# A change to a kernel

A Trainium2 kernel in raw Bass. Each change is traced through the code before it is run; then its result is given, and at the end why.

## The inputs

From the reference program:

~~~python
kernel_name = 'mk_seq_postln_d1_jaxref_r4_0f82a4'
~~~

The reference program's inputs, by name, type and shape:

~~~text
L0_attn_x: float32 [16, 512, 256]
L0_attn_w_q: float32 [256, 256]
L0_attn_w_k: float32 [256, 256]
L0_attn_w_v: float32 [256, 256]
L0_attn_w_o: float32 [256, 256]
L0_ffn_W_base: float32 [256, 256]
L0_ffn_b_base: float32 [256]
L0_ffn_W_enc: float32 [8, 256, 64]
L0_ffn_b_enc: float32 [8, 64]
L0_ffn_W_dec: float32 [8, 64, 256]
L0_ffn_b_dec: float32 [8, 256]
L0_ffn_W_down: float32 [8, 256, 64]
L0_ffn_b_down: float32 [8, 64]
L0_ffn_W_up: float32 [8, 64, 256]
L0_ffn_b_up: float32 [8, 256]
L0_ffn_connected_idx: int32 [8]
~~~

## The kernel

This version passes the check below. Parts that the changes do not touch are left out, as marked.

~~~python
from contextlib import ExitStack
import numpy as np
import concourse.bass as bass
from concourse import mybir
ACT = mybir.ActivationFunctionType
ALU = mybir.AluOpType
AX_X = mybir.AxisListType.X
F32 = mybir.dt.float32
F32R = mybir.dt.float32r
BF16 = mybir.dt.bfloat16
I32 = mybir.dt.int32
P = 128
B, S, E = 16, 512, 256
H, HD = 16, 16
N, HE, R = 8, 64, 64
TT = S // P
EC = E // P
HC = P // HD
SLOTS = 16
GROUP = 4
KPARTS = ("hi", "hi", "mid", "hi", "lo", "mid")
QPARTS = ("hi", "mid", "hi", "lo", "hi", "mid")
PART = {"hi": 0, "mid": 1, "lo": 2}
STACK = len(KPARTS) * HD
MROWS = 2
BLOCKS = N * HE // P
GW = E + 1 + P
EPS = 1e-5
WAYS = 2
LAGS = 5
STACK_INC = 16 * 2 * len(KPARTS)
def nth(b, per, k):
    return b * per + (k + 1)
def build(nc, x, xT, wqT, wkT, wvT, woT, W_base, b_base, encT, b_enc, W_dec, decT, b_dec, b_decT,
          W_down, b_down, W_up, b_up, cidx, cosT, sinT, ident, iota, halves, out):
    with ExitStack() as ctx:
        def sb(name, shape, dt=F32):
            return ctx.enter_context(nc.sbuf_tensor(name, shape, dt))
        def psum(name, shape):
            return ctx.enter_context(nc.psum_tensor(name, shape, F32))
        def sem(name):
            return ctx.enter_context(nc.semaphore(name))
# ... lines 43 to 52 left out
        iot = sb("iot", [1, 2, N])
# ... lines 54 to 58 left out
        cidf = sb("cidf", [1, N])
# ... lines 60 to 84 left out
        lm = sb("lm", [1, 4])
        cand = sb("cand", [1, 4, N])
        idx = sb("idx", [1, 1], I32)
# ... lines 88 to 92 left out
        res2 = sb("res2", [P, TT, E])
# ... lines 94 to 102 left out
        ps_c = psum("ps_c", [P, S])
# ... lines 104 to 111 left out
        xt_in = sem("xt_in")
# ... lines 113 to 128 left out
        stat_mm = sem("stat_mm")
        loss_mm = sem("loss_mm")
        down_mm = sem("down_mm")
        fin_mm = sem("fin_mm")
# ... lines 133 to 137 left out
        stat_rd = sem("stat_rd")
        pick_st = sem("pick_st")
        mid_st = sem("mid_st")
        ylo_st = sem("ylo_st")
# ... lines 142 to 150 left out
        xhi_st = sem("xhi_st")
# ... lines 152 to 156 left out
        xlo_st = sem("xlo_st")
# ... lines 158 to 166 left out
        pr_tmp = pr[:, :, :, :].rearrange("p u j s -> p (u j s)")
        decT_tmp = pr_tmp[:, 0:EC * S].rearrange("p (c n) -> p c n", c=EC)
        wenc_tmp = pr_tmp[:, EC * S:2 * EC * S].rearrange("p (c n) -> p c n", c=EC)
        wo_tmp = pr_tmp[:, 2 * EC * S:2 * EC * S + EC * E].rearrange("p (c n) -> p c n", c=EC)
        wbase_tmp, wq_tmp, wk_tmp = (
            pr_tmp[:, 2 * EC * S + k * EC * E:2 * EC * S + (k + 1) * EC * E].rearrange(
                "p (c n) -> p c n", c=EC) for k in (1, 2, 3))
        wv_tmp = x1[:, 0:EC, 0:E]
        junk = res1[:, :, :].rearrange("p t e -> p (t e)")
        xraw = res2[:, :, :].rearrange("p (c t) e -> p c (t e)", c=EC)
        benc_tmp = midT[0:1, :]
        bdec_row = oT[0:1, :, :].rearrange("p g s -> p (g s)").rearrange("p (n e) -> p n e", n=N)
        bpart_tmp = res1[0:1, 0, :]
        bleft_tmp = res1[0:1, 2:4, :].rearrange("p t e -> p (t e)")
        def exists(b):
            return not isinstance(b, int) or 0 <= b < B
        def tok(t):
            return slice(P * t, P * (t + 1))
        def run(eng, step, setup=()):
            first, last = LAGS, B - 1
            for it in range(first):
                step(it, it % WAYS)
                if it < len(setup):
                    setup[it]()
            with eng.Fori(first, last - WAYS + 1, WAYS) as it:
                nc.disable_value_cache = True
                for w in range(WAYS):
                    eng.get_value_cache().barrier()
                    step(it + w if w else it, (first + w) % WAYS)
            nc.disable_value_cache = False
            for it in range(last, B + LAGS - 1):
                step(it, it % WAYS)
        block = ctx.enter_context(nc.Block())
        @block.sync
        def _(sp):
            n = [0]
            def wait(sem, value):
                sp.wait_ge(sem, value)
                if not isinstance(value, int):
                    sp.sem_inc(sp_passed, 1)
            def const(dst, src):
                sp.dma_start(dst, src).then_inc(const_in, 16)
                n[0] += 1
            def by_chunk(w):
                return w.rearrange("(c p) n -> p c n", p=P)
            def load_x(b):
                sp.dma_start(xraw, by_chunk(xT[b])).then_inc(xt_in, 16)
# ... lines 214 to 222 left out
            const(wenc_tmp, by_chunk(encT))
            const(iot[0:1, :, :], iota)
            const(half[:, :], halves)
            const(bdecT[:, :, :], by_chunk(b_decT))
# ... lines 227 to 233 left out
            const(wup[R + 1:R + 2, :], b_base)
            const(cand[0:1, 3, :].bitcast(I32), cidx)
            assert n[0] == CONSTS, n[0]
            def stack_chunk(b, par, c):
                wait(split, nth(b, 4, 2 * c + 1))
                if exists(b - 2):
                    wait(s_mm, nth(b - 2, 64, 32 * c + 31))
                for t in range(len(KPARTS)):
                    rows = slice(HD * t, HD * (t + 1))
                    heads = slice(HC * c, HC * (c + 1))
                    sp.dma_start(qs[rows, par, heads, :], parts[:, 0, PART[QPARTS[t]], :]
                                 ).then_inc(stack_in[c], 16)
                    sp.dma_start(ks[rows, par, heads, :], parts[:, 1, PART[KPARTS[t]], :]
                                 ).then_inc(stack_in[c], 16)
            def max_rows(b, par, c):
                wait(mt_st, nth(b, 4, 2 * c + 1))
                if exists(b - 2):
                    wait(s_mm, nth(b - 2, 64, 32 * c + 31))
                for k in range(MROWS):
                    sp.dma_start(qs[STACK + k:STACK + k + 1, par, HC * c:HC * (c + 1), :],
                                 mneg[:, k, :]).then_inc(mrow_in[c], 16)
            def store(b, j):
                wait(out_rd, nth(b, 4, 2 * j + 1))
                sp.dma_start(out[b].rearrange("(t p) e -> p t e", p=P)[:, 2 * j:2 * j + 2, :],
                             res2[:, 2 * j:2 * j + 2, :]).then_inc(out_st[j], 16)
            def adapter(b):
                wait(pick_st, nth(b, 7, 6))
                a = sp.value_load(idx[0:1, 0:1], min_val=0, max_val=N - 1)
                if exists(b - 1):
                    wait(fin_mm, nth(b - 1, 2, 1))
# ... lines 264 to 271 left out
            def step(it, par):
                b0, b1, b2, b3, b4 = it, it - 1, it - 2, it - 3, it - 4
                for s in range(SLOTS):
                    if s == 0 and exists(b3):
                        if exists(b3 - 1):
                            wait(x1_st, nth(b3 - 1, 4, 3))
                            wait(stat_rd, nth(b3 - 1, 4, 3))
                        sp.dma_start(res1[:, :, :], x[b3].rearrange("(t p) e -> p t e", p=P)
                                     ).then_inc(xres_in, 16)
                    if s == 1 and exists(b4):
                        adapter(b4)
                    if s == 4 and exists(b2):
                        max_rows(b2, par, 1)
                    if s == 5 and exists(b0):
                        stack_chunk(b0, par, 0)
                    if s == 10 and exists(b1):
                        max_rows(b1, 1 - par, 0)
                    if s in (11, 12) and exists(b4):
                        store(b4, s - 11)
                    if s == 13 and exists(b0) and exists(b0 + 1):
                        if exists(b4):
                            for j in range(2):
                                wait(out_st[j], 16 * (b4 + 1))
                        elif exists(b3):
                            wait(yt_mm, nth(b3, 2, 1))
                        elif it:
                            wait(xlo_st, nth(b0, 2, 1))
                        load_x(b0 + 1)
                    if s == 14 and exists(b0):
                        stack_chunk(b0, par, 1)
            run(sp, step)
            for j in range(2):
                wait(out_st[j], 16 * B)
        @block.gpsimd
        def _(pool):
            nc.gpsimd.memset(vs[:, :, :, :, HD:HD + 1], 1.0).then_inc(setup_pool, 1)
            pool.wait_ge(setup_pool, 1)
            nc.gpsimd.memset(mhalf[:, :], -0.5).then_inc(setup_pool, 1)
            pool.wait_ge(setup_pool, 2)
            nc.gpsimd.memset(wdn2[:, :, :, :].bitcast(F32), 0.0).then_inc(setup_pool, 1)
            pool.wait_ge(setup_pool, 3)
            def split_down(b):
                pool.wait_ge(adapter_in, 64 * (b + 1))
                if exists(b - 1):
                    pool.wait_ge(down_mm, nth(b - 1, 1, 0))
                    pool.wait_ge(wdn_st, nth(b - 1, 2, 1))
                if not isinstance(b, int):
                    pool.sem_inc(pool_passed, 1)
                nc.gpsimd.tensor_copy(wdn2[:, HI, :, 0:R], wdn[:, :, :]).then_inc(wdn_st, 1)
                pool.wait_ge(wdn_st, nth(b, 2, 0))
                nc.gpsimd.tensor_tensor(wdn2[:, LO, :, 0:R], wdn[:, :, :],
                                        wdn2[:, HI, :, 0:R].bitcast(F32),
                                        ALU.subtract).then_inc(wdn_st, 1)
            def inv_std(b, j, var, ve, rstd, done):
                pool.wait_ge(var, nth(b, 8, 4 * j + 3))
                nc.gpsimd.tensor_tensor(rstd[:, 2 * j:2 * j + 2], ve[:, 2 * j:2 * j + 2],
                                        mhalf[:, :], ALU.pow).then_inc(done, 1)
            def normalise(b, j, rready, res, mv, rstd, dst, done):
                pool.wait_ge(rready, nth(b, 2, j))
                if not isinstance(b, int):
                    pool.sem_inc(pool_passed, 1)
                for t in (2 * j, 2 * j + 1):
                    nc.gpsimd.tensor_scalar(dst[:, t, 0:E], res[:, t, :], mv[:, t, 0:1],
                                            rstd[:, t:t + 1], ALU.subtract,
                                            ALU.mult).then_inc(done, 1)
            def low_x(b, par):
                for c in range(EC):
                    pool.wait_ge(xhi_st, nth(b, 2, c))
                    nc.gpsimd.tensor_tensor(xt[:, par, LO, c, :], xraw[:, c, :],
                                            xt[:, par, HI, c, :].bitcast(F32),
                                            ALU.subtract).then_inc(xlo_st, 1)
            def rotate(b, n):
                pool.wait_ge(rope_rd, nth(b, 4, n))
                for k, (src, turn) in enumerate(((rope, cos), (rem, sin))):
                    nc.gpsimd.tensor_tensor(src[:, :], src[:, :], turn[:, :],
                                            ALU.mult).then_inc(rope_mul, 1)
                    pool.wait_ge(rope_mul, nth(b, 8, 2 * n + k))
                nc.gpsimd.tensor_tensor(rope[:, :], rope[:, :], rem[:, :],
                                        ALU.add).then_inc(rope_st, 1)
            def remainder(b, n):
                pool.wait_ge(hi_st, nth(b, 4, n))
                nc.gpsimd.tensor_tensor(rem[:, :], rope[:, :], parts[:, n % 2, 0, :],
                                        ALU.subtract).then_inc(rem_st, 1)
            def low_part(b, n):
                pool.wait_ge(mid_part_st, nth(b, 4, n))
                nc.gpsimd.tensor_tensor(parts[:, n % 2, 2, :], rem[:, :], parts[:, n % 2, 1, :],
                                        ALU.subtract).then_inc(split, 1)
            def step(it, par):
                b0, b3, b4 = it, it - 3, it - 4
                for s in range(SLOTS):
                    if s == 3 and exists(b4):
                        split_down(b4)
                    if s in (6, 7) and exists(b3):
                        j = s - 6
                        inv_std(b3, j, ln1_st, ve1, rstd1, rstd1_st)
                        if exists(b3 - 1):
                            pool.wait_ge(stat_mm, nth(b3 - 1, 4, 3))
                            pool.wait_ge(res2_st, nth(b3 - 1, 2, j))
                        normalise(b3, j, rstd1_st, res1, mv1, rstd1, x1, x1_st)
                    if s in (10, 11) and exists(b4):
                        j = s - 10
                        inv_std(b4, j, ln2_st, ve2, rstd2, rstd2_st)
                        normalise(b4, j, rstd2_st, res2, mv2, rstd2, res2, out_rd)
                    if s - 2 in ROTATE and exists(b0):
                        low_part(b0, ROTATE.index(s - 2))
                    if s - 1 in ROTATE and exists(b0):
                        remainder(b0, ROTATE.index(s - 1))
                    if s in ROTATE and exists(b0):
                        rotate(b0, ROTATE.index(s))
                    if s == SPLIT_X and exists(b0) and exists(b0 + 1):
                        low_x(b0 + 1, 1 - par)
            low_x(0, 0)
            pool.wait_ge(first_in, 16 * 4)
            run(pool, step)
        @block.scalar
        def _(act):
            def copy(dst, src, **kw):
                return nc.scalar.activation(dst, src, ACT.Copy, **kw)
            def exp(b, par, s, j):
                k = 4 * s + j
                act.wait_ge(s_mm, nth(b, 64, k))
                if s >= 2:
                    act.wait_ge(pv_mm, nth(b, 16, s - 2))
                elif exists(b - 1):
                    act.wait_ge(pv_mm, nth(b - 1, 16, 14 + s))
                nc.scalar.activation(pr[:, s % 2, j, :], ps_s[:, k % 2, :], ACT.Exp,
                                     scale=float(HD) ** -0.5).then_inc(exp_st, 1)
            def store_o(b, g):
                act.wait_ge(pv_mm, nth(b, 16, 4 * g + 3))
                if exists(b - 1):
                    act.wait_ge(ot_mm, nth(b - 1, 4, 3))
                copy(oT[:, g, :], ps_o[:, :]).then_inc(o_st, 1)
            def store_v(b, par, j):
                act.wait_ge(v_mm, nth(b, 2, j))
                if exists(b - 2):
                    act.wait_ge(pv_mm, nth(b - 2, 16, 15))
                copy(vs[:, par, 2 * j:2 * j + 2, :, 0:HD],
                     ps_a[:, :].rearrange("p (t h d) -> p t h d", t=2, h=H)).then_inc(v_st, 1)
            def store_yt(b, j):
                act.wait_ge(yt_mm, nth(b, 2, j))
                if exists(b - 1):
                    act.wait_ge(wo_mm, nth(b - 1, 2, 1))
                copy(yT[:, HI, :, 2 * P * j:2 * P * (j + 1)],
                     ps_a[:, :].rearrange("p (c s) -> p c s", c=EC)).then_inc(yt_st, 1)
            def store_x1t(b, j):
                act.wait_ge(x1t_mm, nth(b, 2, j))
                if exists(b - 1):
                    act.wait_ge(fin_mm, nth(b - 1, 2, 1))
                for c in range(EC):
                    copy(x1T[:, HI, c, 2 * P * j:2 * P * (j + 1)], ps_c[:, 2 * P * c:2 * P * (c + 1)],
                         accum_out=xsum[:, c, j:j + 1]).then_inc(x1t_st, 1)
            def store_h(b, t, bank):
                act.wait_ge(enc_mm, nth(b, 4, t))
                if exists(b - 1):
                    act.wait_ge(stat_mm, nth(b - 1, 4, 3))
                nc.scalar.activation(hh[:, t, :], bank[:, :], ACT.Relu).then_inc(h_st, 1)
            def high_x(b, par):
                act.wait_ge(xt_in, 16 * (b + 1))
                if exists(b - 2):
                    act.wait_ge(v_mm, nth(b - 2, 2, 1))
                for c in range(EC):
                    copy(xt[:, par, HI, c, :], xraw[:, c, :]).then_inc(xhi_st, 1)
            def store_qk(b, n):
                act.wait_ge(qk_mm, nth(b, 4, n))
                if n or exists(b - 1):
                    act.wait_ge(split, nth(b, 4, n - 1))
                copy(rope[:, :], ps_a[:, :])
                copy(rem[0:64, :], ps_a[64:P, :])
                copy(rem[64:P, :], ps_a[0:64, :]).then_inc(rope_rd, 1)
            def high_part(b, n):
                act.wait_ge(rope_st, nth(b, 4, n))
                if n >= 2:
                    act.wait_ge(stack_in[0], STACK_INC * (b + 1))
                elif exists(b - 1):
                    act.wait_ge(stack_in[1], STACK_INC * b)
                copy(parts[:, n % 2, 0, :], rope[:, :]).then_inc(hi_st, 1)
            def middle_part(b, n):
                act.wait_ge(rem_st, nth(b, 4, n))
                copy(parts[:, n % 2, 1, :], rem[:, :]).then_inc(mid_part_st, 1)
            def step(it, par):
                b0, b1, b2, b3 = it, it - 1, it - 2, it - 3
                for s in range(SLOTS):
                    if exists(b2):
                        exp(b2, par, s, 0)
                    if exists(b3):
                        if s == 8:
                            store_x1t(b3, 0)
                        if s in (9, 10, 11, 12):
                            store_h(b3, s - 9, ps_c if s == 11 else ps_b)
                    if exists(b2):
                        exp(b2, par, s, 1)
                    if s == 4 and exists(b3):
                        store_yt(b3, 0)
                    if s in (10, 11) and exists(b1):
                        store_v(b1, 1 - par, s - 10)
                    if s in ROTATE and exists(b0):
                        store_qk(b0, ROTATE.index(s))
                    if exists(b2):
                        exp(b2, par, s, 2)
                    if s in (4, 8, 12) and exists(b2):
                        store_o(b2, s // 4 - 1)
                    if exists(b2):
                        exp(b2, par, s, 3)
                    if s == 0 and exists(b3):
                        store_o(b3, 3)
                    if s == 5 and exists(b3):
                        store_yt(b3, 1)
                    if s == 9 and exists(b3):
                        store_x1t(b3, 1)
                    if s - 1 in ROTATE and exists(b0):
                        high_part(b0, ROTATE.index(s - 1))
                    if s - 2 in ROTATE and exists(b0):
                        middle_part(b0, ROTATE.index(s - 2))
                    if s == SPLIT_X and exists(b0) and exists(b0 + 1):
                        high_x(b0 + 1, 1 - par)
            def setup_over():
                act.wait_ge(setup_dve, SETUP_DVE)
                act.wait_ge(setup_pool, 3)
            high_x(0, 0)
            run(act, step, (lambda: None, setup_over))
        @block.vector
        def _(dve):
            n = [0]
            def setup(ins):
                ins.then_inc(setup_dve, 1)
                n[0] += 1
            def seen():
                dve.wait_ge(setup_dve, n[0])
            def split_weight(w, raw):
                setup(nc.vector.tensor_copy(w[:, HI, :, :], raw))
                seen()
                setup(nc.vector.tensor_tensor(w[:, LO, :, :], raw, w[:, HI, :, :].bitcast(F32),
                                              ALU.subtract))
# ... lines 505 to 530 left out
            seen()
            setup(nc.vector.tensor_scalar(wstat[:, :, 0:E], wdec_tmp, -2.0, None, ALU.mult))
            for m in range(BLOCKS):
                setup(nc.vector.tensor_tensor_reduce(junk[:, 0:E], wdec_tmp[:, m, :],
                                                     bdec_tmp[:, m, :], 2.0, 0.0, ALU.mult,
                                                     ALU.add, wstat[:, m, E:E + 1]))
                seen()
            for a in range(N):
                setup(nc.vector.tensor_tensor_reduce(junk[0:1, 0:E], bdec_row[:, a, :],
                                                     bdec_row[:, a, :], float(S), 0.0, ALU.mult,
                                                     ALU.add, bnorm[0:1, a:a + 1]))
                seen()
            setup(nc.vector.tensor_scalar(bdecT[:, :, :], bdecT[:, :, :], -2.0, None, ALU.mult))
            setup(nc.vector.tensor_copy(cidf[:, :], cand[0:1, 3, :].bitcast(I32)))
            dve.wait_ge(setup_pe, 1)
            for k in range(2):
# ... lines 547 to 552 left out
            def maximum(b, par, s, t):
                k = 4 * s + t
                dve.wait_ge(m_mm, nth(b, 64, k))
                if k == 0 and exists(b - 2):
                    dve.wait_ge(mt_mm, nth(b - 2, 2, 1))
                nc.vector.tensor_reduce(mx[:, par, t, s:s + 1], ps_m[:, k % 2, :], AX_X,
                                        ALU.max).then_inc(mx_rd, 1)
            def negate(b, c):
                dve.wait_ge(mt_mm, nth(b, 2, c))
                if c:
                    dve.wait_ge(mrow_in[0], 16 * MROWS * (b + 1))
                elif exists(b - 1):
                    dve.wait_ge(mrow_in[1], 16 * MROWS * b)
                nc.vector.tensor_scalar(mneg[:, 0, :], ps_a[0:HC, :], -1.0, None,
                                        ALU.mult).then_inc(mt_st, 1)
                dve.wait_ge(mt_st, nth(b, 4, 2 * c))
                nc.vector.scalar_tensor_tensor(out=mneg[:, 1, :], in0=ps_a[0:HC, :], scalar=-1.0,
                                               in1=mneg[:, 0, :], op0=ALU.mult,
                                               op1=ALU.subtract).then_inc(mt_st, 1)
            def divide(b, t):
                dve.wait_ge(ot_mm, nth(b, 4, t))
                if t or exists(b - 1):
                    dve.wait_ge(y_st, nth(b, 8, 2 * t - 1))
                v = ps_b[:, :].rearrange("p (h d) -> p h d", h=H)
                nc.vector.reciprocal(rsum[:, :], v[:, :, HD]).then_inc(y_st, 1)
                dve.wait_ge(y_st, nth(b, 8, 2 * t))
                if exists(b + 3):
                    dve.wait_ge(xlo_st, nth(b + 3, 2, 1))
                elif exists(b - 2):
                    dve.wait_ge(out_st[t // 2], 16 * (b - 1))
                nc.vector.tensor_tensor(res2[:, t, :].rearrange("p (h d) -> p h d", h=H),
                                        v[:, :, 0:HD],
                                        rsum[:, :].unsqueeze(2).to_broadcast([P, H, HD]),
                                        ALU.mult).then_inc(y_st, 1)
            def low_y(b, j):
                dve.wait_ge(yt_st, nth(b, 2, j))
                if exists(b - 1):
                    dve.wait_ge(wo_mm, nth(b - 1, 2, 1))
                cols = slice(2 * P * j, 2 * P * (j + 1))
                nc.vector.tensor_tensor(yT[:, LO, :, cols],
                                        ps_a[:, :].rearrange("p (c s) -> p c s", c=EC),
                                        yT[:, HI, :, cols].bitcast(F32),
                                        ALU.subtract).then_inc(ylo_st, 1)
            def low_x1(b, j):
                dve.wait_ge(x1t_st, nth(b, 4, 2 * j + 1))
                if exists(b - 1):
                    dve.wait_ge(fin_mm, nth(b - 1, 2, 1))
                cols = slice(2 * P * j, 2 * P * (j + 1))
                nc.vector.tensor_tensor(x1T[:, LO, :, cols],
                                        ps_c[:, :].rearrange("p (c s) -> p c s", c=EC),
                                        x1T[:, HI, :, cols].bitcast(F32),
                                        ALU.subtract).then_inc(x1lo_st, 1)
            def residual(b, j, ready, done, bank, other, res):
                dve.wait_ge(ready, nth(b, 2, j))
                tiles = slice(2 * j, 2 * j + 2)
                nc.vector.tensor_tensor(res[:, tiles, :], bank[:, :].rearrange("p (t e) -> p t e", t=2),
                                        other[:, tiles, 0:E], ALU.add).then_inc(done, 1)
            def moments(b, j, ready, done, res, bn):
                dve.wait_ge(ready, nth(b, 2, j))
                nc.vector.bn_stats(bn[:, 2 * j, :], res[:, 2 * j, :])
                nc.vector.bn_stats(bn[:, 2 * j + 1, :], res[:, 2 * j + 1, :]).then_inc(done, 1)
            def variance(b, j, done, bn, mv, ve, used):
                if exists(b - 1):
                    dve.wait_ge(used, nth(b - 1, 4, 2 * j + 1))
                dve.wait_ge(done, nth(b, 8, 4 * j))
                if not isinstance(b, int):
                    dve.sem_inc(dve_passed, 1)
                nc.vector.bn_aggr(mv[:, 2 * j, :], bn[:, 2 * j, :]).then_inc(done, 1)
                nc.vector.bn_aggr(mv[:, 2 * j + 1, :], bn[:, 2 * j + 1, :]).then_inc(done, 1)
                dve.wait_ge(done, nth(b, 8, 4 * j + 2))
                tiles = slice(2 * j, 2 * j + 2)
                nc.vector.tensor_scalar(ve[:, tiles], mv[:, tiles, 1], EPS, None,
                                        ALU.add).then_inc(done, 1)
            def add1(b, j):
                dve.wait_ge(xres_in, 16 * (b + 1))
                residual(b, j, wo_mm, res1_st, ps_b, res1, res1)
            def add2(b, j):
                if exists(b + 1):
                    dve.wait_ge(yt_mm, nth(b + 1, 2, j))
                elif exists(b - 1):
                    dve.wait_ge(out_st[j], 16 * b)
                residual(b, j, fin_mm, res2_st, ps_c, x1, res2)
            def weigh(b, m):
                dve.wait_ge(stat_mm, nth(b, 4, m))
                if m == 0 and exists(b - 1):
                    dve.wait_ge(loss_mm, nth(b - 1, 1, 0))
                if m or exists(b - 1):
                    dve.wait_ge(stat_rd, nth(b, 4, m - 1))
                bank = ps_b if m % 2 else ps_c
                nc.vector.tensor_tensor_reduce(junk[:, 0:GW], bank[:, 0:GW], wstat[:, m, :], 1.0, 0.0,
                                               ALU.mult, ALU.add,
                                               acc[:, m:m + 1]).then_inc(stat_rd, 1)
            def pick(b):
                k = [0]
                def link(ins):
                    ins.then_inc(pick_st, 1)
                    k[0] += 1
                    if k[0] < 7:
                        dve.wait_ge(pick_st, nth(b, 7, k[0] - 1))
                dve.wait_ge(loss_mm, nth(b, 1, 0))
                if exists(b - 1):
                    dve.wait_ge(adapter_in, 64 * b)
                loss = ps_c[0:1, 0:N]
                link(nc.vector.tensor_reduce(lm[:, 0:1], loss, AX_X, ALU.min))
                link(nc.vector.tensor_scalar(cand[:, 0, :], loss, lm[:, 0:1], -1000.0, ALU.is_le,
                                             ALU.mult))
                link(nc.vector.tensor_tensor(cand[:, 1, :], cand[:, 0, :], iot[:, 1, :], ALU.add))
                link(nc.vector.tensor_reduce(lm[:, 1:2], cand[:, 1, :], AX_X, ALU.min))
                link(nc.vector.tensor_scalar(cand[:, 2, :], iot[:, 0, :], lm[:, 1:2], None,
                                             ALU.is_equal))
                link(nc.vector.tensor_tensor_reduce(cand[:, 0, :], cand[:, 2, :], cidf[:, :], 1.0,
                                                    0.0, ALU.mult, ALU.add, lm[:, 2:3]))
                link(nc.vector.tensor_copy(idx[:, :], lm[:, 2:3]))
            def middle(b):
                dve.wait_ge(down_mm, nth(b, 1, 0))
                if exists(b - 1):
                    dve.wait_ge(fin_mm, nth(b - 1, 2, 1))
                nc.vector.tensor_scalar(midT[0:R, :], ps_c[0:R, :], bdn[:, 0:1], 0.0, ALU.add,
                                        ALU.max).then_inc(mid_st, 1)
            def step(it, par):
                b1, b2, b3, b4 = it - 1, it - 2, it - 3, it - 4
                for s in range(SLOTS):
                    if exists(b1):
                        maximum(b1, 1 - par, s, 0)
                    if exists(b4):
                        if s == 0:
                            weigh(b4, 3)
                        if s == 1:
                            pick(b4)
                        if s == 4:
                            dve.wait_ge(adapter_in, 64 * (b4 + 1))
                            middle(b4)
                        if s == 7:
                            add2(b4, 1)
                        if s in (10, 11):
                            moments(b4, s - 10, res2_st, ln2_st, res2, bn2)
                    if exists(b3):
                        if s in (2, 3, 5):
                            divide(b3, s - 2)
                        if s == 6:
                            add1(b3, 0)
                        if s >= 13:
                            weigh(b3, s - 13)
                    if exists(b1):
                        maximum(b1, 1 - par, s, 1)
                    if s == 4 and exists(b3):
                        divide(b3, 2)
                    if s == 5 and exists(b4):
                        add2(b4, 0)
                    if s == 6 and exists(b3):
                        moments(b3, 0, res1_st, ln1_st, res1, bn1)
                    if s == 7 and exists(b3):
                        add1(b3, 1)
                    if s in (10, 11) and exists(b4):
                        variance(b4, s - 10, ln2_st, bn2, mv2, ve2, out_rd)
                    if s == 9 and exists(b1):
                        negate(b1, 0)
                    if s == 4 and exists(b3):
                        low_y(b3, 0)
                    if s == 8 and exists(b3):
                        low_x1(b3, 0)
                    if exists(b1):
                        maximum(b1, 1 - par, s, 2)
                    if s == 3 and exists(b2):
                        negate(b2, 1)
                    if s == 6 and exists(b3):
                        variance(b3, 0, ln1_st, bn1, mv1, ve1, x1_st)
                    if s == 7 and exists(b3):
                        moments(b3, 1, res1_st, ln1_st, res1, bn1)
                    if exists(b1):
                        maximum(b1, 1 - par, s, 3)
                    if s == 5 and exists(b3):
                        low_y(b3, 1)
                    if s == 9 and exists(b3):
                        low_x1(b3, 1)
                    if s == 7 and exists(b3):
                        variance(b3, 1, ln1_st, bn1, mv1, ve1, x1_st)
            run(dve, step)
        @block.tensor
        def _(pe):
            def mm(dst, lhsT, rhs, first=True, last=True):
                return nc.tensor.matmul(dst, lhsT, rhs, start=first, stop=last,
                                        skip_group_check=True)
            def decoder_products():
                pe.wait_ge(const_in, 16 * CONSTS)
                pe.wait_ge(setup_dve, SETUP_WV)
                for m in range(BLOCKS):
                    for c in range(EC):
                        ins = mm(ps_b[:, tok(m)], decT_tmp[:, c, tok(m)], decT_tmp[:, c, tok(m)],
                                 c == 0, c == EC - 1)
                ins.then_inc(setup_pe, 1)
            def setup_over():
                pe.wait_ge(setup_dve, SETUP_DVE)
                pe.wait_ge(setup_pool, 3)
            def three(dst, x, w, cols, first, last):
                passes = [(c, i, j) for i, j in ((HI, HI), (HI, LO), (LO, HI)) for c in range(EC)]
                for k, (c, i, j) in enumerate(passes):
                    ins = mm(dst, x[:, i, c, cols], w[:, j, c, :], first and k == 0,
                             last and k == len(passes) - 1)
                return ins
            def scores(b, par, s, j):
                g, c = s // TT, s % TT
                h = GROUP * g + j
                if j == 0 and c == 0 and g % 2 == 0:
                    pe.wait_ge(mrow_in[g // 2], 16 * MROWS * (b + 1))
                k = 4 * s + j
                if k >= 2:
                    pe.wait_ge(exp_st, nth(b, 64, k - 2))
                elif exists(b - 1):
                    pe.wait_ge(exp_st, nth(b - 1, 64, 62 + k))
                rows = slice(0, STACK + MROWS)
                mm(ps_s[:, k % 2, :], ks[rows, par, h, tok(c)], qs[rows, par, h, :]).then_inc(s_mm, 1)
            def max_scores(b, par, s, t):
                if t == 0 and s % HC == 0:
                    pe.wait_ge(stack_in[s // HC], STACK_INC * (b + 1))
                k = 4 * s + t
                if k >= 2:
                    pe.wait_ge(mx_rd, nth(b, 64, k - 2))
                elif exists(b - 1):
                    pe.wait_ge(mx_rd, nth(b - 1, 64, 62 + k))
                rows = slice(0, STACK)
                mm(ps_m[:, k % 2, :], qs[rows, par, s, tok(t)], ks[rows, par, s, :]).then_inc(m_mm, 1)
            def values(b, par, s):
                g, c = s // TT, s % TT
                if c == 0:
                    if g:
                        pe.wait_ge(o_st, nth(b, 4, g - 1))
                    elif exists(b - 1):
                        pe.wait_ge(o_st, nth(b - 1, 4, 3))
                if s == 0:
                    pe.wait_ge(v_st, nth(b, 2, 1))
                pe.wait_ge(exp_st, nth(b, 64, 4 * s + 3))
                for j in range(GROUP):
                    ins = mm(ps_o[32 * j:32 * j + HD + 1, :], vs[:, par, c, GROUP * g + j, :],
                             pr[:, s % 2, j, :], c == 0, c == TT - 1)
                ins.then_inc(pv_mm, 1)
            def project(b, par, n):
                c = n // 2
                if n == 0:
                    pe.wait_ge(xlo_st, nth(b, 2, 1))
                if n == 0:
                    if exists(b - 1):
                        pe.wait_ge(rope_rd, nth(b - 1, 4, 3))
                elif n == 2 and exists(b - 3):
                    pe.wait_ge(ylo_st, nth(b - 3, 2, 1))
                elif n == 2 and exists(b - 2):
                    pe.wait_ge(mt_st, nth(b - 2, 4, 3))
                elif n == 3 and exists(b - 1):
                    pe.wait_ge(v_st, nth(b - 1, 2, 1))
                else:
                    pe.wait_ge(rope_rd, nth(b, 4, n - 1))
                three(ps_a[:, :], wk if n % 2 else wq, xt[:, par, :, :, :], tok(c), True,
                      True).then_inc(qk_mm, 1)
            def project_v(b, par, j):
                if j:
                    pe.wait_ge(v_st, nth(b, 2, 0))
                else:
                    pe.wait_ge(mt_st, nth(b, 4, 1))
                for t in range(2):
                    ins = three(ps_a[:, E * t:E * (t + 1)], xt[:, par, :, :, :], wv,
                                tok(2 * j + t), True, True)
                ins.then_inc(v_mm, 1)
            def turn_maxima(b, par, c):
                pe.wait_ge(mx_rd, nth(b, 64, 32 * c + 31))
                if c and exists(b + 2):
                    pe.wait_ge(rope_rd, nth(b + 2, 4, 1))
                elif c and exists(b + 1):
                    pe.wait_ge(rope_rd, nth(b + 1, 4, 3))
                elif c:
                    pe.wait_ge(v_st, nth(b, 2, 1))
                elif exists(b + 1):
                    pe.wait_ge(rope_rd, nth(b + 1, 4, 2))
                else:
                    pe.wait_ge(ylo_st, nth(b - 2, 2, 1))
                for t in range(TT):
                    ins = nc.tensor.transpose(ps_a[0:HC, tok(t)], mx[:, par, t, HC * c:HC * (c + 1)],
                                              idn[:, :])
                ins.then_inc(mt_mm, 1)
            def turn_o(b, t):
                if t:
                    pe.wait_ge(y_st, nth(b, 8, 2 * t - 1))
                else:
                    pe.wait_ge(o_st, nth(b, 4, 3))
                    if exists(b - 1):
                        pe.wait_ge(stat_rd, nth(b - 1, 4, 3))
                for g in range(H // GROUP):
                    ins = nc.tensor.transpose(ps_b[:, tok(g)], oT[:, g, tok(t)], idn[:, :])
                ins.then_inc(ot_mm, 1)
            def turn_y(b, j):
                pe.wait_ge(y_st, nth(b, 8, 4 * j + 3))
                if j:
                    pe.wait_ge(ylo_st, nth(b, 2, 0))
                elif exists(b + 1):
                    pe.wait_ge(mt_st, nth(b + 1, 4, 3))
                else:
                    pe.wait_ge(ylo_st, nth(b - 1, 2, 1))
                for c in range(EC):
                    for t in range(2):
                        ins = nc.tensor.transpose(ps_a[:, tok(2 * c + t)], res2[:, 2 * j + t, tok(c)],
                                                  idn[:, :])
                ins.then_inc(yt_mm, 1)
            def output(b, j):
                pe.wait_ge(ylo_st, nth(b, 2, j))
                if j:
                    pe.wait_ge(res1_st, nth(b, 2, 0))
                else:
                    pe.wait_ge(y_st, nth(b, 8, 7))
                for t in range(2):
                    ins = three(ps_b[:, E * t:E * (t + 1)], yT, wo, tok(2 * j + t), True, True)
                ins.then_inc(wo_mm, 1)
            def turn_x1(b, j):
                pe.wait_ge(x1_st, nth(b, 4, 2 * j + 1))
                if j:
                    pe.wait_ge(x1lo_st, nth(b, 2, 0))
                elif exists(b - 1):
                    pe.wait_ge(res2_st, nth(b - 1, 2, 1))
                for c in range(EC):
                    for t in range(2):
                        ins = nc.tensor.transpose(ps_c[:, tok(2 * c + t)], x1[:, 2 * j + t, tok(c)],
                                                  idn[:, :])
                ins.then_inc(x1t_mm, 1)
            def encode(b, t, bank):
                pe.wait_ge(x1lo_st, nth(b, 2, t // 2))
                if t == 0:
                    pe.wait_ge(res1_st, nth(b, 2, 1))
                elif t == 1:
                    pe.wait_ge(h_st, nth(b, 4, 0))
                elif t == 2:
                    pe.wait_ge(x1lo_st, nth(b, 2, 1))
                else:
                    pe.wait_ge(h_st, nth(b, 4, 1))
                mm(bank[:, :], ones3[:, :], bias3[:, :], True, False)
                three(bank[:, :], x1T, wenc, tok(t), False, True).then_inc(enc_mm, 1)
            def statistics(b, m):
                bank = ps_b if m % 2 else ps_c
                if m == 0:
                    pe.wait_ge(h_st, nth(b, 4, 3))
                elif m >= 2:
                    pe.wait_ge(stat_rd, nth(b, 4, m - 2))
                for t in range(TT):
                    mm(bank[:, 0:E + 1], hh[:, t, tok(m)], x1[:, t, :], t == 0, t == TT - 1)
            def statistics_h(b, m):
                bank = ps_b if m % 2 else ps_c
                for t in range(TT):
                    ins = mm(bank[:, E + 1:GW], hh[:, t, tok(m)], hh[:, t, tok(m)], t == 0,
                             t == TT - 1)
                ins.then_inc(stat_mm, 1)
            def losses(b):
                pe.wait_ge(stat_rd, nth(b, 4, 3))
                for c in range(EC):
                    for j in range(2):
                        mm(ps_c[0:1, 0:N], xsum[:, c, j:j + 1], bdecT[:, c, :], c == 0 and j == 0,
                           False)
                mm(ps_c[0:1, 0:N], one1[:, :], bnorm[:, :], False, False)
                for m in range(BLOCKS):
                    ins = mm(ps_c[0:1, 2 * m:2 * m + 2], acc[:, m:m + 1], half[:, :], False,
                             m == BLOCKS - 1)
                ins.then_inc(loss_mm, 1)
            def down(b):
                pe.wait_ge(wdn_st, nth(b, 2, 1))
                pe.wait_ge(pick_st, nth(b, 7, 1))
                three(ps_c[:, :], wdn2, x1T, slice(0, P), True, True).then_inc(down_mm, 1)
            def finish(b, j, t):
                if t == 0:
                    if j:
                        pe.wait_ge(res2_st, nth(b, 2, 0))
                    else:
                        pe.wait_ge(mid_st, nth(b, 1, 0))
                dst, rows = ps_c[:, E * t:E * (t + 1)], tok(2 * j + t)
                three(dst, x1T, wbase, rows, True, False)
                ins = mm(dst, midT[:, rows], wup[:, :], False, True)
                if t:
                    ins.then_inc(fin_mm, 1)
            def step(it, par):
                b0, b1, b2, b3, b4 = it, it - 1, it - 2, it - 3, it - 4
                for s in range(SLOTS):
                    def pair(k):
                        if exists(b2):
                            scores(b2, par, s, k)
                        if exists(b1):
                            max_scores(b1, 1 - par, s, k)
                    pair(0)
                    if s in ROTATE and exists(b0):
                        project(b0, par, ROTATE.index(s))
                    if s == 4 and exists(b3):
                        turn_y(b3, 0)
                    if s == 9 and exists(b1):
                        turn_maxima(b1, 1 - par, 0)
                    if s in (10, 11) and exists(b1):
                        project_v(b1, 1 - par, s - 10)
                    pair(1)
                    if s == 0 and exists(b3):
                        values(b3, 1 - par, SLOTS - 1)
                    elif s and exists(b2):
                        values(b2, par, s - 1)
                    pair(2)
                    if exists(b4):
                        if s == 0:
                            losses(b4)
                        if s == 3:
                            down(b4)
                    if s == 3 and exists(b2):
                        turn_maxima(b2, par, 1)
                    if exists(b4):
                        if s == 4:
                            finish(b4, 0, 0)
                    if exists(b3):
                        if s in (1, 2, 3, 4):
                            turn_o(b3, s - 1)
                        if s == 5:
                            turn_y(b3, 1)
                        if s == 6:
                            output(b3, 1)
                        if s == 9:
                            turn_x1(b3, 1)
                        if s in (10, 11):
                            encode(b3, s - 8, ps_c if s == 10 else ps_b)
                        if s >= 12:
                            statistics(b3, s - 12)
# ... lines 972 to 989 left out
HI, LO = 0, 1
CONSTS = 10 + N + 4
SETUP_WV = 4 + 8 + 2
SETUP_QK = 4
SETUP_DVE = 8 + 2 * 6 + 6 + 1 + BLOCKS + N + 2 + 2
SPLIT_X = 14
ROTATE = (0, 3, 8, 12)
def _layouts(inp):
    def c(a):
        return np.ascontiguousarray(a)
    x = np.asarray(inp["L0_attn_x"])
    d = {"x": c(x), "xT": c(x.transpose(0, 2, 1))}
# ... lines 1002 to 1018 left out
    angles = np.power(f(10000.0), f(2.0) * np.arange(HD // 2, dtype=f) / f(HD))
    theta = (angles[:, None] * np.arange(S, dtype=f)[None, :]).astype(np.float64)
    turn = np.repeat(np.cos(theta).astype(f), HC, axis=0)
    d["cosT"] = c(np.concatenate([turn, turn]))
# ... lines 1023 to 1028 left out
def kernel(**inputs):
    import concourse.bacc as bacc
    from concourse.bass_utils import run_bass_kernel_spmd
    nc = bacc.Bacc("TRN2", target_bir_lowering=False, num_devices=1)
    arrays = _layouts(inputs)
    args = {k: nc.dram_tensor(k, a.shape, mybir.dt.from_np(a.dtype), kind="ExternalInput").ap()
            for k, a in arrays.items()}
    out = nc.dram_tensor("out", (B, S, E), F32, kind="ExternalOutput").ap()
    build(nc, **args, out=out)
    r = run_bass_kernel_spmd(nc, [arrays], core_ids=[0])
    return r.results[0]["out"]
~~~

## The check

Each version is built for the chip and then run in the instruction-level simulator with its race detector on. The run must end, and the outputs must be finite and agree with the reference within bounds. A version can fail by a data race, a semaphore race, a deadlock, NaN or inf, wrong values, a read of memory that it has not written, or a refusal by the build. The simulator fills memory that was never written with NaN and refuses most reads of bytes that still belong to an earlier tile.

## Change 1, to the kernel above

~~~diff
--- before.py
+++ after.py
@@ -182,6 +182,8 @@
             return not isinstance(b, int) or 0 <= b < B
         def tok(t):
             return slice(P * t, P * (t + 1))
+        def x_slot(it):
+            return 4 if isinstance(it, int) and it == 0 else SPLIT_X
         def run(eng, step, setup=()):
             first, last = LAGS, B - 1
             for it in range(first):
@@ -288,7 +290,7 @@
                         max_rows(b1, 1 - par, 0)
                     if s in (11, 12) and exists(b4):
                         store(b4, s - 11)
-                    if s == 13 and exists(b0) and exists(b0 + 1):
+                    if s == x_slot(it) - 1 and exists(b0) and exists(b0 + 1):
                         if exists(b4):
                             for j in range(2):
                                 wait(out_st[j], 16 * (b4 + 1))
@@ -378,7 +380,7 @@
                         remainder(b0, ROTATE.index(s - 1))
                     if s in ROTATE and exists(b0):
                         rotate(b0, ROTATE.index(s))
-                    if s == SPLIT_X and exists(b0) and exists(b0 + 1):
+                    if s == x_slot(it) and exists(b0) and exists(b0 + 1):
                         low_x(b0 + 1, 1 - par)
             low_x(0, 0)
             pool.wait_ge(first_in, 16 * 4)
@@ -460,14 +462,14 @@
                             store_h(b3, s - 9, ps_c if s == 11 else ps_b)
                     if exists(b2):
                         exp(b2, par, s, 1)
-                    if s == 4 and exists(b3):
-                        store_yt(b3, 0)
                     if s in (10, 11) and exists(b1):
                         store_v(b1, 1 - par, s - 10)
                     if s in ROTATE and exists(b0):
                         store_qk(b0, ROTATE.index(s))
                     if exists(b2):
                         exp(b2, par, s, 2)
+                    if s == 4 and exists(b3):
+                        store_yt(b3, 0)
                     if s in (4, 8, 12) and exists(b2):
                         store_o(b2, s // 4 - 1)
                     if exists(b2):
@@ -482,7 +484,7 @@
                         high_part(b0, ROTATE.index(s - 1))
                     if s - 2 in ROTATE and exists(b0):
                         middle_part(b0, ROTATE.index(s - 2))
-                    if s == SPLIT_X and exists(b0) and exists(b0 + 1):
+                    if s == x_slot(it) and exists(b0) and exists(b0 + 1):
                         high_x(b0 + 1, 1 - par)
             def setup_over():
                 act.wait_ge(setup_dve, SETUP_DVE)
@@ -642,27 +644,27 @@
                 nc.vector.tensor_tensor_reduce(junk[:, 0:GW], bank[:, 0:GW], wstat[:, m, :], 1.0, 0.0,
                                                ALU.mult, ALU.add,
                                                acc[:, m:m + 1]).then_inc(stat_rd, 1)
+            def link(b, k, ins):
+                ins.then_inc(pick_st, 1)
+                if k < 6:
+                    dve.wait_ge(pick_st, nth(b, 7, k))
+            def least(b):
+                dve.wait_ge(loss_mm, nth(b, 1, 0))
+                loss = ps_c[0:1, 0:N]
+                link(b, 0, nc.vector.tensor_reduce(lm[:, 0:1], loss, AX_X, ALU.min))
+                link(b, 1, nc.vector.tensor_scalar(cand[:, 0, :], loss, lm[:, 0:1], -1000.0,
+                                                   ALU.is_le, ALU.mult))
+                link(b, 2, nc.vector.tensor_tensor(cand[:, 1, :], cand[:, 0, :], iot[:, 1, :],
+                                                   ALU.add))
+                link(b, 3, nc.vector.tensor_reduce(lm[:, 1:2], cand[:, 1, :], AX_X, ALU.min))
             def pick(b):
-                k = [0]
-                def link(ins):
-                    ins.then_inc(pick_st, 1)
-                    k[0] += 1
-                    if k[0] < 7:
-                        dve.wait_ge(pick_st, nth(b, 7, k[0] - 1))
-                dve.wait_ge(loss_mm, nth(b, 1, 0))
                 if exists(b - 1):
                     dve.wait_ge(adapter_in, 64 * b)
-                loss = ps_c[0:1, 0:N]
-                link(nc.vector.tensor_reduce(lm[:, 0:1], loss, AX_X, ALU.min))
-                link(nc.vector.tensor_scalar(cand[:, 0, :], loss, lm[:, 0:1], -1000.0, ALU.is_le,
-                                             ALU.mult))
-                link(nc.vector.tensor_tensor(cand[:, 1, :], cand[:, 0, :], iot[:, 1, :], ALU.add))
-                link(nc.vector.tensor_reduce(lm[:, 1:2], cand[:, 1, :], AX_X, ALU.min))
-                link(nc.vector.tensor_scalar(cand[:, 2, :], iot[:, 0, :], lm[:, 1:2], None,
-                                             ALU.is_equal))
-                link(nc.vector.tensor_tensor_reduce(cand[:, 0, :], cand[:, 2, :], cidf[:, :], 1.0,
-                                                    0.0, ALU.mult, ALU.add, lm[:, 2:3]))
-                link(nc.vector.tensor_copy(idx[:, :], lm[:, 2:3]))
+                link(b, 4, nc.vector.tensor_scalar(cand[:, 2, :], iot[:, 0, :], lm[:, 1:2], None,
+                                                   ALU.is_equal))
+                link(b, 5, nc.vector.tensor_tensor_reduce(cand[:, 0, :], cand[:, 2, :], cidf[:, :],
+                                                          1.0, 0.0, ALU.mult, ALU.add, lm[:, 2:3]))
+                link(b, 6, nc.vector.tensor_copy(idx[:, :], lm[:, 2:3]))
             def middle(b):
                 dve.wait_ge(down_mm, nth(b, 1, 0))
                 if exists(b - 1):
@@ -678,7 +680,7 @@
                         if s == 0:
                             weigh(b4, 3)
                         if s == 1:
-                            pick(b4)
+                            least(b4)
                         if s == 4:
                             dve.wait_ge(adapter_in, 64 * (b4 + 1))
                             middle(b4)
@@ -695,6 +697,8 @@
                             weigh(b3, s - 13)
                     if exists(b1):
                         maximum(b1, 1 - par, s, 1)
+                    if s == 1 and exists(b4):
+                        pick(b4)
                     if s == 4 and exists(b3):
                         divide(b3, 2)
                     if s == 5 and exists(b4):
@@ -707,8 +711,6 @@
                         variance(b4, s - 10, ln2_st, bn2, mv2, ve2, out_rd)
                     if s == 9 and exists(b1):
                         negate(b1, 0)
-                    if s == 4 and exists(b3):
-                        low_y(b3, 0)
                     if s == 8 and exists(b3):
                         low_x1(b3, 0)
                     if exists(b1):
@@ -721,8 +723,8 @@
                         moments(b3, 1, res1_st, ln1_st, res1, bn1)
                     if exists(b1):
                         maximum(b1, 1 - par, s, 3)
-                    if s == 5 and exists(b3):
-                        low_y(b3, 1)
+                    if s in (4, 5) and exists(b3):
+                        low_y(b3, s - 4)
                     if s == 9 and exists(b3):
                         low_x1(b3, 1)
                     if s == 7 and exists(b3):
@@ -934,8 +936,6 @@
                     pair(0)
                     if s in ROTATE and exists(b0):
                         project(b0, par, ROTATE.index(s))
-                    if s == 4 and exists(b3):
-                        turn_y(b3, 0)
                     if s == 9 and exists(b1):
                         turn_maxima(b1, 1 - par, 0)
                     if s in (10, 11) and exists(b1):
@@ -945,6 +945,8 @@
                         values(b3, 1 - par, SLOTS - 1)
                     elif s and exists(b2):
                         values(b2, par, s - 1)
+                    if s == 4 and exists(b3):
+                        turn_y(b3, 0)
                     pair(2)
                     if exists(b4):
                         if s == 0:
~~~

### Trace

1. Hunks in order.
- `x_slot(it)` is new: 4 for the integer 0, else `SPLIT_X` = 14.
- sync `step`: the `load_x(b0 + 1)` branch moves to slot `x_slot(it) - 1`; it touches `xraw` (a view of `res2`) and `xt_in`.
- gpsimd `step`: `low_x(b0 + 1, 1 - par)` moves to `x_slot(it)`; it touches `xraw`, `xt`, `xhi_st`, `xlo_st`.
- scalar: `store_yt(b3, 0)` moves behind the third `exp`; it touches `ps_a`, `yT`, `yt_st`.
- scalar: `high_x(b0 + 1, 1 - par)` moves to `x_slot(it)`; it touches `xt_in`, `xhi_st`.
- vector: `pick` is cut into `least` (links 0 to 3) and `pick` (links 4 to 6); this touches `lm`, `cand`, `idx`, `pick_st`, `adapter_in`.
- vector `step`: `least(b4)` takes the old place, and `pick(b4)` comes after the second `maximum`.
- vector: `low_y(b3, 0)` moves behind the fourth `maximum`; it touches `ps_a`, `yT`, `ylo_st`.
- tensor: `turn_y(b3, 0)` moves behind `pair(1)` and `values`; it touches `ps_a`, `yt_mm`.

2. `x_slot` itself. In `run`, the first trips pass the integers 0 to 4; the `Fori` passes a symbolic value, so `isinstance(it, int)` is False and 14 comes back. The last trips pass integers from 15 on. Only trip 0 changes: load at slot 3, `high_x` and `low_x` at slot 4. `SPLIT_X` is a module constant set before `build` is called. The name and type are sound.

3. Sync queue on trip 0. At slot 3, b0 = 0, b3 = -3, b4 = -4. The wait ladder is `if exists(b4)` (no), `elif exists(b3)` (no), `elif it: wait(xlo_st, nth(b0, 2, 1))` (it = 0, no). So `load_x(1)` issues with no wait of its own: `sp.dma_start(xraw, by_chunk(xT[b])).then_inc(xt_in, 16)`.
Question: does an earlier wait on the sync queue order it after the readers of x for batch 0? Before the change it stood at slot 13, after slot 5, where `stack_chunk(0, 0, 0)` does `wait(split, nth(b, 4, 2 * c + 1))`, that is `split >= 2`. The chain back from there is `low_part` after `mid_part_st`, after `rem_st`, `hi_st`, `rope_st`, `rope_rd`, `qk_mm`; and `project(0, 0, 0)` starts with `pe.wait_ge(xlo_st, nth(b, 2, 1))`, that is `xlo_st >= 2`. So `split >= 2` implied that both `low_x(0, 0)` subtractions, and the `high_x(0, 0)` copies before them, were finished. That was the whole protection on trip 0.

4. The same queue now. Slots 0 to 3 of trip 0 issue nothing else: slot 0 needs b3, slot 1 needs b4, and `max_rows` and `stack_chunk` come at slot 4 or later. The printed setup is `const(...)` calls, each a `dma_start` with an increment and no wait. Some setup lines between them are left out (214 to 222 and 227 to 233), so a wait there cannot be excluded by sight; nothing printed shows one.
On the printed lines, the write of x for batch 1 into `xraw` has no order against three earlier uses of the same 128 partitions of `res2`:
- the batch 0 write by `load_x(0)`, whose completion sync has not waited on;
- the reads `copy(xt[:, par, HI, c, :], xraw[:, c, :])` in `high_x(0, 0)`;
- the reads in `low_x(0, 0)`, `nc.gpsimd.tensor_tensor(xt[:, par, LO, c, :], xraw[:, c, :], ...)`.
The page on DMA in the Trainium skill says that two DMAs on the same engine or queue are not ordered in completion, and that the completion semaphore is what orders them. Being first on the sync queue therefore gives `load_x(0)` no protection, and nothing at all holds the DMA behind the scalar and gpsimd readers. This is a write against reads on different engines, and it follows from the program order on every schedule.

5. The count on `xt_in` in the same window. `high_x(0, 0)` waits for `xt_in >= 16`; with both loads possibly in flight, the second one's increments can help fill the 16. The DMA page of the Trainium skill describes this: two DMAs in flight sharing one semaphore let a wait pass before the first has landed. So a semaphore race stands beside the data race, with the same cause. Later trips do not have it: at trip 1 the ladder takes `elif it` with `xlo_st >= 4`, which closes the reads of batch 1.

6. Do the trip 0 moves on scalar and gpsimd block anything? Scalar slot 4: `high_part(0, 1)` comes before `high_x(1, 1)`, which waits `xt_in >= 32` and finds it from slot 3 of sync. Gpsimd slot 4: `remainder(0, 1)` needs `hi_st >= 2`, given by that `high_part`, then `low_x(1, 1)` waits `xhi_st >= 3` and 4. `middle_part(0, 1)` at slot 5 does not depend on `low_x`. No cycle. The destination is `xt` parity 1, first used here.

7. `turn_y`, `store_yt`, `low_y` at a middle trip, it = 8, b3 = 5, b2 = 6. The tensor queue at slot 4 runs `pair(0)`, `pair(1)`, `values(6, par, 3)`, `turn_y(5, 0)`, `pair(2)`. `turn_y` waits `y_st >= 44` (divides 0 and 1, at vector slots 2 and 3) and `mt_st >= 28` (negate at slot 3). Scalar runs `exp` 16, 17 and 18, then `store_yt`; `exp` 18 needs `pair(2)`, which follows `turn_y`. `low_y(5, 0)` follows `maximum` k = 19, which needs the slot 4 fourth pair (in left-out lines). `turn_y(5, 1)` at slot 5 waits `ylo_st >= 11`, met by the slot 4 `low_y`. The next write of `ps_a` still sits behind `ylo_st`, so no bank overlap appears.

8. `least` and `pick`. `least` waits `loss_mm >= b + 1`; links 0 to 3 each wait for their own value 7b + 1 to 7b + 4. Link 4 reads `lm[:, 1:2]` after the k = 3 wait. `maximum` between them writes only `mx`. `adapter_in >= 64 * b` used to precede link 0; which writes escape it now? `lm[:, 0:2]` and `cand` rows 0 and 1 are vector-only, and their last users of b - 1 were waited at k <= 5. `idx`, which sync reads by `value_load`, and `lm[:, 2:3]` are written after the wait that `pick` keeps. `down` waits `pick_st >= 7b + 2`, both loss reads, before it overwrites `ps_c`. The split holds.

9. Weighing. The slot-order moves and the cut of `pick` close. The early load of batch 1 loses the transitive order through `split >= 2`, and the `elif it` arm skips trip 0. The unordered write of `xraw` against its batch 0 write and readers exists on every schedule; the shared `xt_in` count is a second fault from the same line. The data race is ranked first, with the semaphore race as the alternative report; a wait in the left-out setup lines is the only escape. The forecast is a data race on `xraw` at trip 0.

Verdict before the run: it fails with a data race (chance of passing: 7 in 100).

### Result

The version failed with a data race.

~~~text
RaceCondition: Single-core race (core 0)
WRITE(res2) without proper synchronization with prior op READ(res2) which is Pool instruction #9, but this WRITE is only synchronized with Pool instructions through #4. The current op is SDMA packets on HWDGE queue of SP (qSPDynamicHW) engines 0,1,2,3,4,5,6,7,8,9,10,11,12,13,14,15 (#27 on engine 0).
Prior Instruction I-945 :  PL TensorTensor wait:S[xhi_st]>=1 out=[dt.float32r@xt_set+1024:[[4096, 128], [1, 512]]] in=[dt.float32@res2_set:[[1024, 128], [1, 512]], dt.float32@xt_set:[[4096, 128], [1, 512]]] op=AluOpType.subtract  update:S[xlo_st]++1
Current Instruction I-79 :  SP DMACopy out=[dt.float32@res2_set:[[1024, 128], [512, 2], [1, 512]]] in=[dt.float32@xT_set+131072:[[512, 128], [65536, 2], [1, 512]]] queue=qSPDynamicHW mode=Copy oob_is_err=True cce_op=AluOpType.bypass single_packet=False ant_dge_precooked=True  update:S[xt_in]+=16
~~~

## Trying a fix

Step 4 found it. I-945 is chunk 0 of `low_x(0, 0)`, Pool #9, reading `res2`; I-79 is `load_x(1)`, since `xT_set+131072` is E*S, batch 1. Its Pool order stops at #4. Trip 0 needs the existing arm's wait: `xlo_st` at least 2.

~~~diff
--- before.py
+++ after.py
@@ -297,5 +297,5 @@
                         elif exists(b3):
                             wait(yt_mm, nth(b3, 2, 1))
-                        elif it:
+                        else:
                             wait(xlo_st, nth(b0, 2, 1))
                         load_x(b0 + 1)
~~~

`xlo_st >= 2` puts both `low_x(0, 0)` reads, the `high_x(0, 0)` copies and the first load before `load_x(1)`, which also separates the two loads' increments of `xt_in`. Both `low_x(0, 0)` subtractions precede the Pool trips, so no cycle appears. The value is an integer, so `sp_passed` keeps its count. The remaining risk is a fault hidden in the moved `turn_y`, `low_y` or `pick`, whose printed waits appear to close. Chance of passing: 90 in 100.

The patched version passed the check.

The run confirms that the batch 1 load, made to wait for `xlo_st` >= 2, is free of the reported race, in the simulator; no chip ran it. The patch cures the fault: the wait covers the readers it must and no later work. It gives up nothing of the change: the load stays at slot 3, and later trips keep their arms. The printed code shows no other place to mend. The shared `xt_in` count had no run of its own.

## Why change 1 failed

The deciding rule comes from the code and the message: a DMA that overwrites a buffer must wait for the buffer's readers on other engines, here scalar and gpsimd. The skill pages add that the issuing sequencer does any waiting for a DMA and that engines run independently, so a chip could lose batch 0 data; this was not run. Before the change, the wait for `split` in `stack_chunk(0, par, 0)` stood ahead of the load and protected it on trip 0.

The trace in hindsight. Steps 3 and 4 decided it, and both hold.

The result settles the order against the Pool read. The scalar reads and the batch 0 write are not in the message; on the printed lines they are likely unordered too. The partial Pool order comes from no printed sync wait, and the message does not say where it comes from. Step 4's reservation about left-out setup lines was fair; whatever stands there does not cover the read.

Step 5's second fault on `xt_in` is not shown by the message. The patched version does not have it: `xlo_st` >= 2 follows `high_x(0, 0)`, which waited for `xt_in` >= 16. Step 7 leaned on a left-out fourth pair, and the pass of the patched version agrees with steps 6 to 8 in the simulator.

To carry over. When a load into a reused buffer moves earlier in its queue, list the waits it used to stand behind and check that its own guard, or a wait that still stands ahead of it, covers every trip, including the first one, where a test such as `elif it:` skips the guard.
